# Category-conditioned gated feed-forward with integer-coded activations and weights, plus residual

A Trainium2 kernel in raw Bass, and a series of changes to it. Each change is traced through the code, then its result is given.

TensorE multiplies each batch of x by the conditioning matrix that SP fetches for its category, DVE adds the bias, and the result is turned into integer codes split into two f16 parts. Gate and up products then run as 2 × 8 chunks of 12 tiles through six PSUM banks; ACT copies the tiles into `stage`, DVE takes their maxima, and the pieces go to DRAM scratch. Later phases reload 32 pieces of 1536 columns through small rings, ACT and Pool form sigmoid codes, DVE forms the gated codes and the maxima of their products with up, and the down product adds the residual x. One SBUF arena is reused under many names at fixed offsets, so buffers of different phases share bytes. Only counting semaphores, such as tile_done, step_done, umag_made and max_used, order the engines.

## The inputs

The reference program's inputs, by name, type and shape:

~~~text
x: float32 [32, 128, 512]
itok_B_0_63: int32 [32]
L0_cond_W: float32 [64, 512, 512]
L0_cond_b: float32 [64, 512]
L0_ffn_w_gate: float32 [1536, 512]
L0_ffn_w_up: float32 [1536, 512]
L0_ffn_w_down: float32 [512, 1536]
~~~

## The kernel

This version passes the check below. Parts that the changes do not touch are left out, as marked.

~~~python
from contextlib import ExitStack
import concourse.bass as bass
from concourse import mybir
B, S, H = 32, 128, 512
CATS = 64
INNER = 1536
BLOCK = 32
P = 128
CHUNK = 512
CHUNKS = B * S // CHUNK
BPC = CHUNK // S
KH = H // P
NT = INNER // P
ROW = NT * CHUNK
PIECE_TILES = 3
PIECE = PIECE_TILES * CHUNK
Q = NT // PIECE_TILES
PIECES = Q * CHUNKS
WCOLS = INNER * H // P
WBLOCKS = WCOLS // BLOCK
TILE_BLOCKS = 512 // BLOCK
SLICES = 3
WSLICES = WCOLS // 512
BANKS = 6
FIRST_STEPS, LOOP_STEPS = 8, 6
HALF = 5
ACT_STEPS = (11, 11, 10)
GSLOTS = 3
CSLOTS = 4
USLOTS = 6
MAG_SLOT = {1: 1, 3: 1, 4: 2, 5: 1}
ACT_QMAX = 32767.0
W_QMAX = 7.0
TINY = 1e-12
ROUND = 1.5 * 2.0 ** 23
ROUND32 = ROUND * 32
RMAX = bass.bass_isa.ReduceOp.max
def adaln_ffn(nc, x, cats, cond_w, cond_b, w_gate, w_up, w_down, out):
    f32, f16, i16 = mybir.dt.float32, mybir.dt.float16, mybir.dt.int16
    i32, u16, bf16 = mybir.dt.int32, mybir.dt.uint16, mybir.dt.bfloat16
    ALU, ACT, AX = mybir.AluOpType, mybir.ActivationFunctionType, mybir.AxisListType
    gate_dram = nc.dram_tensor("gate_scratch", (PIECES, P, PIECE), f32, kind="Internal").ap()
    up_dram = nc.dram_tensor("up_scratch", (PIECES, P, PIECE), f32, kind="Internal").ap()
    gcode_dram = nc.dram_tensor("gate_code_scratch", (PIECES, P, PIECE), i16, kind="Internal").ap()
    ctx = ExitStack()
    with ctx:
        arena = ctx.enter_context(nc.sbuf_tensor("arena", [P, 207 * 1024], mybir.dt.uint8))
        base = nc.sbuf_base - 207 * 1024
        def place(name, offset, shape, dt):
            return nc.alloc_sbuf_tensor_at(name, [P] + shape, dt, offset=base + offset)
        K = 1024
        wt_gate = place("wt_gate", 0, [2, KH, INNER], f16)
        gate_ring = place("gate_ring", 0, [GSLOTS, PIECE], f32)
        cond_head = place("cond_head", 24 * K, [CHUNKS - 1, KH, CHUNK], f32)
        xq_head = place("xq_head", 24 * K, [CHUNKS - 1, 2, KH, CHUNK], f16)
        bias_rows = place("bias_rows", 80 * K, [H], f32)
        onehot = place("onehot", 82 * K, [B], f32)
        xcode = place("xcode", 84 * K, [KH * CHUNK], i16)
        wd_tile = place("wd_tile", 88 * K, [INNER], f32)
        mag = place("mag", 80 * K, [2, PIECE], i16)
        junk = place("junk", 86 * K, [PIECE], bf16)
        neg = place("neg", 89 * K, [PIECE], i16)
        act_codes = place("act_codes", 0, [PIECES, PIECE], i16)
        wt_up = place("wt_up", 96 * K, [2, KH, INNER], f16)
        wt_down = place("wt_down", 120 * K, [2, NT, H], f16)
        w_ring = place("w_ring", 96 * K, [BPC, KH, H], f32)
        x_ring = place("x_ring", 128 * K, [BPC, H], f32)
        xt = place("xt", 136 * K, [2, KH, S], f32)
        R = 144 * K
        wf = place("wf", R, [WSLICES, 512], f32)
        ws = place("ws", R + 24 * K, [SLICES, 512], f32)
        wparts = place("wparts", R + 30 * K, [SLICES, 2, 512], f16)
        stage = place("stage", R + 36 * K, [2, PIECE_TILES, CHUNK], f32)
        code_ring = place("code_ring", R, [CSLOTS, PIECE], i16)
        sig = place("sig", R + 12 * K, [2, PIECE], f32)
        sigq = place("sigq", R + 24 * K, [2, PIECE], u16)
        cond_last = place("cond_last", R + 48 * K, [1, KH, CHUNK], f32)
        xq_last = place("xq_last", R + 48 * K, [1, 2, KH, CHUNK], f16)
        up_head = place("up_head", 96 * K, [USLOTS - 2, PIECE], f32)
        up_tail = place("up_tail", R + 36 * K, [2, PIECE], f32)
        umag = place("umag", R, [2, PIECE], i16)
        pmag = place("pmag", R + 6 * K, [3, PIECE], i16)
        pjunk = place("pjunk", R + 15 * K, [2, PIECE], bf16)
        pneg = place("pneg", R + 21 * K, [PIECE], i16)
        o_parts = [place("o_parts0", 96 * K, [2, NT, CHUNK], f16), place("o_parts1", R, [2, NT, CHUNK], f16)]
        up_again = place("up_again", R + 24 * K, [2, PIECE], f32)
        ucode = place("ucode", R + 36 * K, [2, PIECE], i16)
        ocode = place("ocode", R + 42 * K, [2, PIECE], i16)
        x_res = place("x_res", R + 48 * K, [2, H], f32)
        y_out = place("y_out", R + 52 * K, [2, H], f32)
        C = R + 56 * K
        wstep = place("wstep", C, [3, WBLOCKS], f32)
        wrecip = place("wrecip", C + 2304, [3, WBLOCKS], f32)
        ident32 = place("ident32", C + 4608, [P], f32)
        ident16 = place("ident16", C + 5120, [P], f16)
        bias = place("bias", C + 5376, [B, KH], f32)
        cat_f = place("cat_f", C + 5888, [B], f32)
        cat_row = place("cat_row", C + 6016, [B], i32)
        part_i = place("part_i", C + 6144, [1], i32)
        part_f = place("part_f", C + 6176, [1], f32)
        cond_max = place("cond_max", C + 6208, [CHUNKS + 1], f32)
        tile_max = place("tile_max", C + 6272, [2, PIECES + 1], f32)
        p_max = place("p_max", C + 6560, [2, FIRST_STEPS], f32)
        o_max = place("o_max", C + 6624, [2, USLOTS], f32)
        NS = 48
        scal = place("scal", C + 6688, [NS], f32)
        cat_id = place("cat_id", C + 6880, [B], i32)
        assert C + 7008 <= 207 * K
        def cond_chunk_at(i):
            last = isinstance(i, int) and i == CHUNKS - 1
            return cond_last[:, 0:1, :, :] if last else cond_head[:, bass.ds(i, 1), :, :]
        def xq_at(i, part):
            last = isinstance(i, int) and i == CHUNKS - 1
            return xq_last[:, 0:1, part, :, :] if last else xq_head[:, bass.ds(i, 1), part, :, :]
        def act_piece(n):
            return act_codes[:, bass.ds(n, 1), :].rearrange("p a n -> p (a n)")
        def up_slot(s):
            return up_head[:, s, :] if s < USLOTS - 2 else up_tail[:, s - USLOTS + 2, :]
        def gate_step(i, u):
            if isinstance(i, int) and i == 0:
                return u, u % GSLOTS, u // GSLOTS
            lead = FIRST_STEPS - LOOP_STEPS
            return LOOP_STEPS * i + lead + u, (lead + u) % GSLOTS, LOOP_STEPS // GSLOTS * i + (lead + u) // GSLOTS
        def steps_of(i):
            return FIRST_STEPS if isinstance(i, int) and i == 0 else LOOP_STEPS
        names = iter(range(NS))
        def scalar_column():
            n = next(names)
            return scal[:, n:n + 1]
        psum = [ctx.enter_context(nc.psum_tensor(f"bank{n}", [P, CHUNK], f32)) for n in range(6)]
        wt_bank = ctx.enter_context(nc.psum_tensor("wt_bank", [P, 2, KH, P], f16))
        bias_bank = ctx.enter_context(nc.psum_tensor("bias_bank", [P, 512], f32))
        def sem(name):
            return ctx.enter_context(nc.semaphore(name))
        idx_in, bias_in, wgate_in, wup_in = sem("idx_in"), sem("bias_in"), sem("wgate_in"), sem("wup_in")
        w_in = [sem(f"w_in{n}") for n in range(BPC)]
        x_in = [sem(f"x_in{n}") for n in range(BPC)]
        consts, idents = sem("consts"), sem("idents")
        onehot_made, bias_summed, bias_ready = sem("onehot_made"), sem("bias_summed"), sem("bias_ready")
        x_turned, x_copied = sem("x_turned"), sem("x_copied")
        cond_done, cond_copied = sem("cond_done"), sem("cond_copied")
        w_scaled, w_rounded, w_stepped = sem("w_scaled"), sem("w_rounded"), sem("w_stepped")
        w_high, w_low, w_turned, wt_ready = sem("w_high"), sem("w_low"), sem("w_turned"), sem("wt_ready")
        wscale_ready = sem("wscale_ready")
        wblocks_maxed = sem("wblocks_maxed")
        wdown_tile_in, wdown_maxed = sem("wdown_tile_in"), sem("wdown_maxed")
        wdown_in = [sem(f"wdown_in{m}") for m in range(KH)]
        xcode_made, xhigh_made, xq_ready = sem("xcode_made"), sem("xhigh_made"), sem("xq_ready")
        tile_done, tile_copied, piece_maxed = sem("tile_done"), sem("tile_copied"), sem("piece_maxed")
        part_maxed = sem("part_maxed")
        stage_out = [sem(f"stage_out{n}") for n in range(2)]
        gate_in = [sem(f"gate_in{n}") for n in range(GSLOTS)]
        gcode_out = [sem(f"gcode_out{n}") for n in range(GSLOTS)]
        gcode_in = [sem(f"gcode_in{n}") for n in range(CSLOTS)]
        code_made, sig_made, sigq_pool, sigq_made = sem("code_made"), sem("sig_made"), sem("sigq_pool"), sem("sigq_made")
        neg_made, mag_made, mag_act, step_done = sem("neg_made"), sem("mag_made"), sem("mag_act"), sem("step_done")
        up_in = [sem(f"up_in{n}") for n in range(USLOTS)]
        umag_made, pmag_made, pmag_act, max_used = sem("umag_made"), sem("pmag_made"), sem("pmag_act"), sem("max_used")
        up_again_in = [sem(f"up_again_in{n}") for n in range(2)]
        ucode_made, prod_used = sem("ucode_made"), sem("prod_used")
        ocode_made, ohigh_made, o_ready = sem("ocode_made"), sem("ohigh_made"), sem("o_ready")
        xres_in = [sem(f"xres_in{n}") for n in range(2)]
        y_out_done = [sem(f"y_out_done{n}") for n in range(2)]
        out_done, y_made = sem("out_done"), sem("y_made")
        p_merged, o_merged = sem("p_merged"), sem("o_merged")
        part_max, all_max = sem("part_max"), sem("all_max")
        scalar_step, scale_ready = sem("scalar_step"), sem("scale_ready")
        pm = [scalar_column() for _ in range(8)]
        am = [scalar_column() for _ in range(8)]
        (WG, COND, WU, WD, GATE, ACTV, UP, PROD) = range(8)
        w_mul = [scalar_column() for _ in range(3)]
        w_div = [scalar_column() for _ in range(3)]
        s_x, k_x = scalar_column(), scalar_column()
        s_g, k_g, s_u, k_u = (scalar_column() for _ in range(4))
        c_p, s_p, k_p = (scalar_column() for _ in range(3))
        c_o, s_o, k_o, k_y = (scalar_column() for _ in range(4))
        tmp = [scalar_column() for _ in range(3)]
        R_X, R_GATE, R_ACT, R_UP, R_PROD = 1, 2, 3, 4, 5
        x_flat = x
        wg_view = w_gate.rearrange("(n p) h -> p n h", p=P)
        wu_view = w_up.rearrange("(n p) h -> p n h", p=P)
        wd_view = w_down.rearrange("(m p) i -> p m i", p=P)
        wf_down = wf[:, :, :].rearrange("p (m j) c -> p m (j c)", m=KH)
        def piece_rows(dram, n):
            return dram[bass.ds(n, 1), :, :].rearrange("a p n -> (a p) n")
        def held(eng, value):
            if not isinstance(value, int):
                eng.compute_val(value)
            return value
        block = ctx.enter_context(nc.Block())
        @block.sync
        def _(sp):
            def load_x_batch(i, r, first):
                b = BPC * i + r
                if not first:
                    turned = held(sp, b - BPC + 1)
                    sp.wait_ge(idx_in, 16)
                    sp.wait_ge(x_turned, turned)
                sp.dma_start(x_ring[:, r, :],
                             x_flat[bass.ds(b, 1), :, :].rearrange("a s d -> (a s) d")).then_inc(x_in[r], 16)
            def load_w_batch(i, r, first):
                b = BPC * i + r
                cat = sp.value_load(cat_id[0:1, bass.ds(b, 1)], min_val=0, max_val=CATS - 1)
                sp.wait_ge(idx_in, 16)
                if not first:
                    sp.wait_ge(cond_done, b - BPC + 1)
                sp.dma_start(w_ring[:, r, :, :],
                             cond_w[bass.ds(cat, 1), :, :].rearrange("a (k p) h -> p (a k) h", p=P))\
                    .then_inc(w_in[r], 16)
# ... lines 210 to 216 left out
            def load_chunk(i, gate_part):
                for r in range(BPC):
                    load_x_batch(i, r, False)
                    load_w_batch(i, r, False)
                    if gate_part is not None and r % 2 == 1:
                        at = SLICES * (gate_part + r // 2)
                        sp.dma_start(wf[:, at:at + SLICES, :], wg_view[:, at:at + SLICES, :]).then_inc(wgate_in, 16)
# ... lines 224 to 237 left out
            def load_gate(n, s):
                sp.dma_start(gate_ring[:, s, :], piece_rows(gate_dram, n)).then_inc(gate_in[s], 16)
            def gate_codes(i, last):
                for u in range(steps_of(i)):
                    n, s, _ = gate_step(i, u)
                    made = held(sp, n + 1)
                    sp.wait_ge(idx_in, 16)
                    sp.wait_ge(code_made, made)
                    sp.dma_start(piece_rows(gcode_dram, n), code_ring[:, s, :]).then_inc(gcode_out[s], 16)
                    if not last or u < LOOP_STEPS - GSLOTS:
                        load_gate(n + GSLOTS, s)
            sp.wait_ge(stage_out[0], 16 * PIECES // 2)
# ... lines 250 to 257 left out
            def load_codes(n, s):
                sp.dma_start(code_ring[:, s, :], piece_rows(gcode_dram, n)).then_inc(gcode_in[s], 16)
            sp.wait_ge(step_done, PIECES)
            for s in range(GSLOTS):
                sp.wait_ge(gcode_out[s], 16 * ((PIECES - s + GSLOTS - 1) // GSLOTS))
            for s in range(CSLOTS):
                load_codes(s, s)
            with sp.Fori(1, PIECES // CSLOTS) as turn:
                for s in range(CSLOTS):
                    used = held(sp, PIECES + CSLOTS * turn + s - CSLOTS + 1)
                    sp.wait_ge(idx_in, 16)
                    sp.wait_ge(step_done, used)
                    load_codes(CSLOTS * turn + s, s)
            def load_up(n, s):
                sp.dma_start(up_slot(s), piece_rows(up_dram, n)).then_inc(up_in[s], 16)
            for n in range(2):
                sp.wait_ge(stage_out[n], 16 * (PIECES - 1))
            sp.wait_ge(tile_done, 2 * NT * CHUNKS)
            for s in range(USLOTS - 2):
                load_up(s, s)
            for n in range(2):
                sp.wait_ge(stage_out[n], 16 * PIECES)
            for s in range(USLOTS - 2, USLOTS):
                sp.wait_ge(umag_made, s - USLOTS + 3)
                load_up(s, s)
            with sp.Fori(1, (PIECES - 2) // USLOTS) as turn:
                for s in range(USLOTS):
                    used = held(sp, 2 + USLOTS * turn + s - USLOTS + 1)
                    sp.wait_ge(idx_in, 16)
                    sp.wait_ge(umag_made, used)
                    load_up(USLOTS * turn + s, s)
            def load_again(n, q):
                sp.dma_start(up_again[:, q % 2, :], piece_rows(up_dram, n)).then_inc(up_again_in[q % 2], 16)
            def load_x(b, r):
                sp.dma_start(x_res[:, r % 2, :], x_flat[bass.ds(b, 1), :, :].rearrange("a s d -> (a s) d"))\
                    .then_inc(xres_in[r % 2], 16)
            sp.wait_ge(step_done, 2 * PIECES)
            for q in range(2):
                load_again(q, q)
                load_x(q, q)
            for q in range(Q):
                sp.wait_ge(prod_used, q + 1)
                load_again(q + 2, q)
            def finish_chunk(i, pairs_left, last):
                for r in range(BPC):
                    if r < pairs_left:
                        used = held(sp, Q * i + Q + r + 1)
                        sp.wait_ge(idx_in, 16)
                        sp.wait_ge(prod_used, used)
                        load_again(Q * i + Q + r + 2, r)
                    made = held(sp, BPC * i + r + 1)
                    sp.wait_ge(idx_in, 16)
                    sp.wait_ge(y_made, made)
                    sp.dma_start(out[bass.ds(BPC * i + r, 1), :, :].rearrange("a s h -> (a s) h"),
                                 y_out[:, r % 2, :]).then_inc(y_out_done[r % 2], 16)
                    if not last or r < 2:
                        load_x(BPC * i + r + 2, r)
            with sp.Fori(0, CHUNKS - 2) as i:
                finish_chunk(i, BPC, False)
            finish_chunk(CHUNKS - 2, 2, False)
            finish_chunk(CHUNKS - 1, 0, True)
            for r in range(2):
                sp.wait_ge(y_out_done[r], 16 * B // 2)
        @block.gpsimd
        def _(pool):
            nc.gpsimd.iota(part_i[:, :], pattern=[[0, 1]], base=0, channel_multiplier=1).then_inc(consts, 1)
            nc.gpsimd.memset(ident32[:, :], 0.0).then_inc(idents, 1)
            nc.gpsimd.memset(ident16[:, :], 0.0).then_inc(idents, 1)
            pool.wait_ge(idents, 2)
            for ident in (ident32, ident16):
                nc.gpsimd.affine_select(out=ident[:, :], in_=ident[:, :], compare_op=ALU.not_equal, fill=1.0,
                                        base=0, pattern=[[-1, P]], channel_multiplier=1).then_inc(idents, 1)
            def over_partitions(which):
                pool.wait_ge(part_max, which + 1)
                nc.gpsimd.partition_all_reduce(am[which], pm[which], P, RMAX).then_inc(all_max, 1)
            for which in (WG, COND, WU, WD, GATE):
                over_partitions(which)
            def codes(i):
                first = isinstance(i, int) and i == 0
                for u in range(steps_of(i)):
                    n, s, turn = gate_step(i, u)
                    loaded, stored = held(pool, 16 * turn + 16), held(pool, 16 * turn)
                    read = held(pool, n - GSLOTS + 1)
                    pool.wait_ge(scale_ready, R_GATE)
                    pool.wait_ge(gate_in[s], loaded)
                    if not first or u >= GSLOTS:
                        pool.wait_ge(gcode_out[s], stored)
                        pool.wait_ge(step_done, read)
                    nc.gpsimd.tensor_scalar(code_ring[:, s, :], gate_ring[:, s, :], k_g, 0.0,
                                            ALU.mult, ALU.add).then_inc(code_made, 1)
                    if u % 2 == 1 and not (first and u == 1):
                        sigmoid_code(n - 2, first and u == 3)
            def sigmoid_code(n, first):
                made, used = held(pool, n + 1), held(pool, n - 1)
                pool.wait_ge(scale_ready, R_GATE)
                pool.wait_ge(sig_made, made)
                if not first:
                    pool.wait_ge(step_done, used)
                nc.gpsimd.tensor_scalar(sigq[:, 1, :], sig[:, 1, :], 65536.0, 65535.0,
                                        ALU.mult, ALU.min).then_inc(sigq_pool, 1)
            pool.wait_ge(scale_ready, R_GATE)
            codes(0)
            with pool.Fori(1, HALF) as i:
                codes(i)
            sigmoid_code(PIECES - 1, False)
            over_partitions(ACTV)
            with pool.Fori(0, PIECES // 2) as pair:
                for s in range(2):
                    made, used = held(pool, PIECES + 2 * pair + s + 1), held(pool, PIECES + 2 * pair + s - 1)
                    pool.wait_ge(scale_ready, R_ACT)
                    pool.wait_ge(sig_made, made)
                    pool.wait_ge(step_done, used)
                    nc.gpsimd.tensor_scalar(sigq[:, s, :], sig[:, s, :], 65536.0, 65535.0,
                                            ALU.mult, ALU.min).then_inc(sigq_pool, 1)
            over_partitions(UP)
            over_partitions(PROD)
        @block.scalar
        def _(act):
            act.dma_start(cat_row[0:CATS, :], cats.rearrange("(a n) -> a n", a=1).to_broadcast([CATS, B]))\
                .then_inc(bias_in, 16)
            act.dma_start(bias_rows[0:CATS, :], cond_b).then_inc(bias_in, 16)
            def copy_xt(i, r, first):
                b = BPC * i + r
                act.wait_ge(x_turned, b + 1)
                if not first or r >= 2:
                    act.wait_ge(cond_done, b - 1)
                nc.scalar.activation(xt[:, r % 2, :, :], psum[4 + r % 2][:, :].rearrange("p (k s) -> p k s", k=KH),
                                     ACT.Copy).then_inc(x_copied, 1)
            def high_part(w, it, j, first):
                n = WSLICES * w + SLICES * it + j
                act.wait_ge(w_stepped, n + 1)
                if not first:
                    act.wait_ge(w_turned, n - SLICES + 1)
                nc.scalar.activation(wparts[:, j, 0, :], ws[:, j, :], ACT.Copy, scale=w_mul[w])\
                    .then_inc(w_high, 1)
            def copy_wt(w, it, j):
                n = WSLICES * w + SLICES * it + j
                act.wait_ge(w_turned, n + 1)
                if w < 2:
                    dst = (wt_gate, wt_up)[w][:, :, :, bass.ds((SLICES * it + j) * P, P)]
                else:
                    dst = wt_down[:, :, 4 * j:4 * j + 4, bass.ds(it * P, P)]
                nc.scalar.activation(dst, wt_bank[:, :, :, :], ACT.Copy).then_inc(wt_ready, 1)
# ... lines 401 to 416 left out
            def copy_tile(i, n, first, dram, side):
                q, t = n // PIECE_TILES, NT * i + n
                done = 16 * (Q // 2) * i + 16 * (q // 2)
                if n % PIECE_TILES == 0 and (not first or q >= 2):
                    act.wait_ge(stage_out[q % 2], done)
                    act.wait_ge(piece_maxed, Q * i + q - 1)
                act.wait_ge(tile_done, t + 1)
                nc.scalar.activation(stage[:, q % 2, n % PIECE_TILES, :], psum[n % BANKS][:, :], ACT.Copy)\
                    .then_inc(tile_copied, 1)
                if n % PIECE_TILES == PIECE_TILES - 1:
                    act.wait_ge(tile_copied, t + 1)
                    act.dma_start(piece_rows(dram, Q * i + q - side * PIECES),
                                  stage[:, q % 2, :, :].rearrange("p t c -> p (t c)")).then_inc(stage_out[q % 2], 16)
            def gate_chunk(i, first, w, late):
                it = i if w == 1 else i - 4
# ... lines 432 to 453 left out
            def sigmoid(i, u):
                n, s, _ = gate_step(i, u)
                act.wait_ge(code_made, n + 1)
                if not (isinstance(i, int) and i == 0 and u < 2):
                    act.wait_ge(step_done, n - 1)
                nc.scalar.activation(sig[:, u % 2, :], code_ring[:, s, :], ACT.Sigmoid, scale=s_g)\
                    .then_inc(sig_made, 1)
                if u % 2 == 1:
                    nc.scalar.activation(mag[:, 1, :], code_ring[:, s, :], ACT.Abs).then_inc(mag_act, 1)
# ... lines 463 to 475 left out
            for c, count in enumerate(ACT_STEPS):
                for t in range(NT):
                    copy_tile(CHUNKS + HALF + c, t, False, up_dram, 1)
                    if t < count:
                        act.wait_ge(gcode_in[n % CSLOTS], 16 * (n // CSLOTS) + 16)
                        if n < 2:
                            act.wait_ge(step_done, PIECES + n - 1)
                        else:
                            act.wait_ge(sigq_pool, PIECES // 2 + n - 1)
                        nc.scalar.activation(sig[:, n % 2, :], code_ring[:, n % CSLOTS, :], ACT.Sigmoid, scale=s_g)\
                            .then_inc(sig_made, 1)
                        n += 1
            def up_magnitude(src, k, piece):
                nc.scalar.activation(umag[:, k % 2, :], src, ACT.Abs, scale=k_u).then_inc(umag_made, 1)
                if k in MAG_SLOT:
                    nc.scalar.activation(pmag[:, MAG_SLOT[k], :], act_piece(piece), ACT.Abs).then_inc(pmag_act, 1)
            def up_magnitudes(turn):
                for v in range(USLOTS):
                    used, loaded = held(act, USLOTS * turn + v + 1), held(act, 16 * turn + 16)
                    act.wait_ge(scale_ready, R_UP)
                    act.wait_ge(up_in[v], loaded)
                    act.wait_ge(max_used, used)
                    up_magnitude(up_slot(v), v, USLOTS * turn + v)
            act.wait_ge(step_done, 2 * PIECES)
            act.wait_ge(scale_ready, R_UP)
            for k in range(2):
                up_magnitude(stage[:, k, :, :].rearrange("p t c -> p (t c)"), k, PIECES - 2 + k)
            with act.Fori(0, (PIECES - 2) // USLOTS) as turn:
                up_magnitudes(turn)
            def up_codes(i, first):
                for q in range(Q):
                    act.wait_ge(up_again_in[q % 2], 32 * i + (16 if q < 2 else 32))
                    if not first or q >= 2:
                        act.wait_ge(prod_used, Q * i + q - 1)
                    nc.scalar.activation(ucode[:, q % 2, :], up_again[:, q % 2, :], ACT.Copy, scale=k_u)\
                        .then_inc(ucode_made, 1)
            act.wait_ge(umag_made, PIECES)
            up_codes(0, True)
            with act.Fori(1, CHUNKS) as i:
                up_codes(i, False)
        @block.tensor
        def _(pe):
            pe.wait_ge(idents, 4)
            def turn_x(i, r, first):
                b = BPC * i + r
                pe.wait_ge(x_in[r], 16 * i + 16)
                if not first or r >= 2:
                    pe.wait_ge(x_copied, b - 1)
                for k in range(KH):
                    mm = nc.tensor.transpose(psum[4 + r % 2][:, k * S:(k + 1) * S],
                                             x_ring[:, r, k * P:(k + 1) * P], ident32[:, :])
                mm.then_inc(x_turned, 1)
            def cond_matmul(i, r, first):
                b = BPC * i + r
                pe.wait_ge(x_copied, b + 1)
                pe.wait_ge(w_in[r], 16 * i + 16)
                if not first:
                    pe.wait_ge(cond_copied, b - BPC + 1)
                for m in range(KH):
                    for k in range(KH):
                        mm = nc.tensor.matmul(psum[r][:, m * S:(m + 1) * S], w_ring[:, r, k, m * P:(m + 1) * P],
                                              xt[:, r % 2, k, :], start=(k == 0), stop=(k == KH - 1))
                mm.then_inc(cond_done, 1)
            def turn_w(w, it, j, first):
                n = WSLICES * w + SLICES * it + j
                pe.wait_ge(w_low, n + 1)
                if not first:
                    pe.wait_ge(wt_ready, n)
                for h in range(2):
# ... lines 545 to 547 left out
            def cond_chunk(i, first, last, weights):
                for r in range(BPC):
                    if r < BPC - 1:
                        turn_x(i, r + 1, first)
                    elif not last:
                        turn_x(i + 1, 0, False)
                    cond_matmul(i, r, first)
# ... lines 555 to 569 left out
            def tile_matmul(i, c, n, wt, first):
                t = NT * i + n
                if not first or n >= BANKS:
                    pe.wait_ge(tile_copied, t - BANKS + 1)
                bank = psum[n % BANKS]
# ... lines 575 to 583 left out
            def gate_chunk(i, w, late):
                it = i if w == 1 else i - 4
                first = isinstance(i, int) and i == 0
                if not first:
                    pe.wait_ge(xq_ready, KH + i)
                for n in range(NT):
                    tile_matmul(i, i, n, wt_gate, first)
                    if late and n >= NT - SLICES:
                        turn_w(w, it, n - NT + SLICES, False)
                    if not late and n % 4 == 3:
                        turn_w(w, it, n // 4, False)
            pe.wait_ge(wt_ready, WSLICES)
# ... lines 596 to 607 left out
            def down_products(h, r, k):
                o_hi, o_lo = (o_parts[h][:, part, k, r * P:(r + 1) * P] for part in range(2))
                nc.tensor.matmul(psum[r][:, :], o_hi, wt_down[:, 0, k, :], start=(k == 0), stop=False)
                nc.tensor.matmul(psum[r][:, :], o_hi, wt_down[:, 1, k, :], start=False, stop=False)
                return nc.tensor.matmul(psum[r][:, :], o_lo, wt_down[:, 0, k, :], start=False, stop=(k == NT - 1))
            def down_chunk(i, h):
                for r in range(BPC):
                    pe.wait_ge(y_made, BPC * i + r - BPC + 1)
                    for k in range(NT):
                        if r == 0 and k % PIECE_TILES == 0:
                            pe.wait_ge(o_ready, Q * i + k // PIECE_TILES + 1)
                        mm = down_products(h, r, k)
                    mm.then_inc(out_done, 1)
# ... lines 621 to 633 left out
        def _(dve):
            steps = [0]
            def link(ins):
                steps[0] += 1
                ins.then_inc(scalar_step, 1)
                dve.wait_ge(scalar_step, steps[0])
            V = nc.vector
# ... lines 641 to 646 left out
            def weight_steps(w, which):
                link(V.tensor_scalar(wstep[:, w, :], wstep[:, w, :], 1.0 / W_QMAX, TINY, ALU.mult, ALU.max))
                link(V.reciprocal(wrecip[:, w, :], wstep[:, w, :]))
                V.tensor_reduce(pm[which], wstep[:, w, :], AX.X, ALU.max).then_inc(part_max, 1)
# ... lines 651 to 662 left out
            def blocks(a, w, it, j):
                at = (SLICES * it + j) * TILE_BLOCKS
                return a[:, w, bass.ds(at, TILE_BLOCKS)].unsqueeze(2).to_broadcast([P, TILE_BLOCKS, BLOCK])
# ... lines 666 to 674 left out
            def low_part(w, it, j):
                n = WSLICES * w + SLICES * it + j
                dve.wait_ge(w_high, n + 1)
                V.scalar_tensor_tensor(out=wparts[:, j, 1, :], in0=ws[:, j, :], scalar=w_mul[w], in1=wparts[:, j, 0, :],
                                       op0=ALU.mult, op1=ALU.subtract).then_inc(w_low, 1)
            def add_bias(i, r):
                b = BPC * i + r
                dve.wait_ge(cond_done, b + 1)
                V.tensor_tensor(cond_chunk_at(i)[:, :, :, r * S:(r + 1) * S].rearrange("p a k s -> p (a k) s"),
                                psum[r][:, :].rearrange("p (k s) -> p k s", k=KH),
                                bias[:, bass.ds(b, 1), :].rearrange("p a k -> p (a k)").unsqueeze(2).to_broadcast([P, KH, S]),
                                ALU.add).then_inc(cond_copied, 1)
# ... lines 687 to 702 left out
            def gate_blocks(m):
                dve.wait_ge(wgate_in, 16 * m + 16)
                part = WBLOCKS // KH
                V.tensor_reduce(wstep[:, 0, m * part:(m + 1) * part],
                                wf[:, SLICES * m:SLICES * (m + 1), :].rearrange("p n (g e) -> p (n g) e", e=BLOCK),
                                AX.X, ALU.max, apply_absolute_value=True).then_inc(wblocks_maxed, 1)
            def after_chunk_3(r):
                if r == 0:
                    gate_blocks(3)
                if r == 1:
                    dve.wait_ge(wblocks_maxed, KH)
                    weight_steps(0, WG)
                if r == 3:
                    weight_scale(0, WG)
# ... lines 717 to 721 left out
            def last_max(r):
                if r >= BPC - 2:
                    dve.wait_ge(cond_copied, B - BPC + r + 1)
                    old = (BPC - 1) * S
                    cols = slice(0, old) if r == BPC - 2 else slice(old, CHUNK)
                    at = CHUNKS - 1 if r == BPC - 2 else CHUNKS
                    link(V.tensor_reduce(cond_max[:, at:at + 1], cond_last[:, 0, :, cols], AX.XY, ALU.max,
                                         apply_absolute_value=True))
# ... lines 730 to 749 left out
            def x_codes(i):
                whole = cond_chunk_at(i).rearrange("p a k s -> p (a k s)")
                V.tensor_scalar(xcode[:, :], whole, k_x, None, ALU.mult).then_inc(xcode_made, 1)
                dve.wait_ge(xcode_made, i + 1)
                split_codes(i)
            def piece_max(i, q, side):
                dve.wait_ge(tile_copied, NT * (CHUNKS * side + i) + PIECE_TILES * (q + 1))
                V.tensor_reduce(tile_max[:, side, bass.ds(Q * i + q, 1)], stage[:, q % 2, :, :].rearrange("p t c -> p (t c)"),
                                AX.X, ALU.max, apply_absolute_value=True).then_inc(piece_maxed, 1)
            def last_piece_max(side):
                for n, (a, b) in enumerate(((0, PIECE_TILES - 1), (PIECE_TILES - 1, PIECE_TILES))):
                    dve.wait_ge(tile_copied, NT * CHUNKS * (side + 1) - PIECE_TILES + b)
                    V.tensor_reduce(tile_max[:, side, PIECES - 1 + n:PIECES + n],
                                    stage[:, 1, a:b, :].rearrange("p t c -> p (t c)"),
                                    AX.X, ALU.max, apply_absolute_value=True)\
                        .then_inc(piece_maxed if n else part_maxed, 1)
            def down_blocks(i):
                dve.wait_ge(wdown_tile_in, 16 * i + 16)
                V.tensor_reduce(wstep[:, 2, bass.ds(i * (WBLOCKS // KH), WBLOCKS // KH)],
                                wd_tile[:, :].rearrange("p (g e) -> p g e", e=BLOCK),
                                AX.X, ALU.max, apply_absolute_value=True).then_inc(wdown_maxed, 1)
            def gate_chunk(i, w):
                it = i if w == 1 else i - 4
                last = isinstance(i, int) and i == CHUNKS - 1
                if not last:
                    x_codes(i + 1)
                for q in range(Q):
# ... lines 777 to 824 left out
            def step_from_max(which, values, unit, step, factor):
                V.tensor_reduce(pm[which], values, AX.X, ALU.max).then_inc(part_max, 1)
                dve.wait_ge(all_max, which + 1)
                link(V.tensor_scalar(tmp[0], am[which], unit, 1.0 / ACT_QMAX, ALU.mult, ALU.mult))
                link(V.tensor_scalar(step, tmp[0], TINY, None, ALU.max))
                link(V.reciprocal(tmp[1], step))
                V.tensor_scalar(factor, tmp[1], unit, None, ALU.mult).then_inc(scale_ready, 1)
# ... lines 832 to 839 left out
            def magnitude(dst, src, negative, done, count):
                V.tensor_scalar(negative, src, -1.0, None, ALU.mult).then_inc(neg_made, 1)
                dve.wait_ge(neg_made, count + 1)
                V.tensor_tensor(dst, src, negative, ALU.max).then_inc(done, 1)
            def max_step(i, u):
# ... lines 845 to 857 left out
                else:
                    dve.wait_ge(mag_act, pair)
                    dve.wait_ge(sigq_pool, pair)
                if not (first and u == 0):
                    dve.wait_ge(step_done, done)
                V.tensor_tensor_reduce(junk[:, :], mag[:, u % 2, :], sigq[:, u % 2, :], 1.0, 0.0, ALU.mult, ALU.max,
                                       p_max[:, 0, u:u + 1]).then_inc(step_done, 1)
            def act_step(n):
                used = -(-(3 * K * (n + 1) - 24 * K) // (8 * K))
                if used > 0:
                    dve.wait_ge(tile_done, NT * (CHUNKS + min(used, CHUNKS - 1)))
                dve.wait_ge(sigq_pool, PIECES // 2 + n + 1)
                V.scalar_tensor_tensor(out=act_piece(n), in0=code_ring[:, n % CSLOTS, :], scalar=k_p,
                                       in1=sigq[:, n % 2, :], op0=ALU.mult, op1=ALU.mult).then_inc(step_done, 1)
            link(V.memset(p_max[:, 1, :], 0.0))
            def up_chunk_max(i):
                u = 0
                for q, count in enumerate((2, 2, 2, 2) if steps_of(i) == FIRST_STEPS else (1, 2, 1, 2)):
# ... lines 876 to 878 left out
                    piece_max(i, q, 1)
                dve.wait_ge(step_done, gate_step(i, u)[0])
                V.tensor_tensor(p_max[:, 1, :], p_max[:, 1, :], p_max[:, 0, :], ALU.max).then_inc(p_merged, 1)
                dve.wait_ge(p_merged, i + 1)
# ... lines 883 to 889 left out
            for c, count in enumerate(ACT_STEPS):
                last = c == len(ACT_STEPS) - 1
                for q in range(Q):
# ... lines 893 to 895 left out
                    if last and q == Q - 1:
                        dve.wait_ge(step_done, 2 * PIECES)
                        magnitude(pmag[:, 0, :], act_piece(PIECES - 2), pneg[:, :], pmag_made, PIECES // 2)
                        last_piece_max(1)
                    else:
# ... lines 901 to 906 left out
            def product_max(v, at, done, umag_count, pmag_sem, pmag_count, first):
                dve.wait_ge(scale_ready, R_UP)
                dve.wait_ge(pmag_sem, pmag_count)
                dve.wait_ge(umag_made, umag_count)
                if not first:
                    dve.wait_ge(max_used, done)
                V.tensor_tensor_reduce(pjunk[:, v % 2, :], pmag[:, at, :], umag[:, v % 2, :], 1.0, 0.0,
                                       ALU.mult, ALU.max, o_max[:, 0, v:v + 1]).then_inc(max_used, 1)
            def merge(count, turn):
                dve.wait_ge(max_used, count)
                V.tensor_tensor(o_max[:, 1, :], o_max[:, 1, :], o_max[:, 0, :], ALU.max).then_inc(o_merged, 1)
                dve.wait_ge(o_merged, turn)
# ... lines 919 to 922 left out
            with dve.Fori(0, (PIECES - 2) // USLOTS) as turn:
                for v in range(USLOTS):
# ... lines 925 to 928 left out
                    else:
                        at, made, count = 0, pmag_made, 2 * turn + v // 2 + 2
                        magnitude(pmag[:, 0, :], act_piece(k - 2), pneg[:, :], pmag_made,
                                  PIECES // 2 + 2 * turn + v // 2 + 1)
                    product_max(v, at, done, umag_count, made, held(dve, count), False)
# ... lines 934 to 938 left out
            def product_codes(i, q, h, first):
# ... lines 940 to 945 left out
                dve.wait_ge(prod_used, n + 1)
                if not first and q == 0:
                    dve.wait_ge(out_done, BPC * (i - 1))
                V.tensor_scalar(high, ocode[:, q % 2, :], ROUND32, ROUND32, ALU.add, ALU.subtract)\
# ... lines 950 to 952 left out
            def finish_tile(i, r, first):
                dve.wait_ge(out_done, BPC * i + r + 1)
                dve.wait_ge(xres_in[r % 2], 32 * i + (16 if r < 2 else 32))
                if not first or r >= 2:
                    dve.wait_ge(y_out_done[r % 2], 32 * i + (0 if r < 2 else 16))
                V.scalar_tensor_tensor(out=y_out[:, r % 2, :], in0=psum[r][:, :], scalar=k_y, in1=x_res[:, r % 2, :],
                                       op0=ALU.mult, op1=ALU.add).then_inc(y_made, 1)
# ... lines 960 to 972 left out
_INS = ['x', 'itok_B_0_63', 'L0_cond_W', 'L0_cond_b', 'L0_ffn_w_gate', 'L0_ffn_w_up', 'L0_ffn_w_down']
_OUTS = [((B, S, H), 'float32')]
def kernel(**inputs):
# ... lines 976 to 981 left out
    for name in _INS:
        a = _np.ascontiguousarray(inputs[name])
        arrays[f"in_{name}_dram"] = a
        args.append(nc.dram_tensor(f"in_{name}_dram", a.shape, _mybir.dt.from_np(a.dtype), kind="ExternalInput").ap())
    for i, (shape, dtype) in enumerate(_OUTS):
        dt = _mybir.dt.from_np(_np.dtype(dtype))
        args.append(nc.dram_tensor(f"out_{i}_dram", shape, dt, kind="ExternalOutput").ap())
# ... lines 989 to 993 left out
~~~

## The check

Each version is built for the chip and then run in the instruction-level simulator with its race detector on. The run must end, and the outputs must be finite and agree with the reference within bounds. A version can fail by a data race (a PSUM bank conflict among them), a semaphore race, a deadlock, NaN or inf, wrong values, a read of memory that it has not written, or a refusal by the build. The simulator fills memory that was never written with NaN and refuses most reads of bytes that still belong to an earlier tile.

## Change 1, to the kernel above

~~~diff
--- before.py
+++ after.py
@@ -80,8 +80,8 @@
         up_tail = place("up_tail", R + 36 * K, [2, PIECE], f32)
         umag = place("umag", R, [2, PIECE], i16)
         pmag = place("pmag", R + 6 * K, [3, PIECE], i16)
-        pjunk = place("pjunk", R + 15 * K, [2, PIECE], bf16)
-        pneg = place("pneg", R + 21 * K, [PIECE], i16)
+        pjunk = place("pjunk", R + 18 * K, [2, PIECE], bf16)
+        pneg = place("pneg", R + 48 * K, [PIECE], i16)
         o_parts = [place("o_parts0", 96 * K, [2, NT, CHUNK], f16), place("o_parts1", R, [2, NT, CHUNK], f16)]
         up_again = place("up_again", R + 24 * K, [2, PIECE], f32)
         ucode = place("ucode", R + 36 * K, [2, PIECE], i16)
@@ -294,6 +294,8 @@
             sp.wait_ge(step_done, 2 * PIECES)
             for q in range(2):
                 load_again(q, q)
+            sp.wait_ge(max_used, PIECES)
+            for q in range(2):
                 load_x(q, q)
             for q in range(Q):
                 sp.wait_ge(prod_used, q + 1)
@@ -499,7 +501,7 @@
             act.wait_ge(step_done, 2 * PIECES)
             act.wait_ge(scale_ready, R_UP)
             for k in range(2):
-                up_magnitude(stage[:, k, :, :].rearrange("p t c -> p (t c)"), k, PIECES - 2 + k)
+                up_magnitude(up_tail[:, k, :], k, PIECES - 2 + k)
             with act.Fori(0, (PIECES - 2) // USLOTS) as turn:
                 up_magnitudes(turn)
             def up_codes(i, first):
~~~

The change moves pjunk and pneg to other offsets, makes SP wait for max_used to reach PIECES before its first load_x, and has ACT read the first two magnitudes through up_tail instead of stage. Two things are to be checked: whether x_res is loaded only after the last read of pneg, and whether every TensorE read of xq_last is over before pneg is first written.

`x_res` covers R + 48 K to R + 52 K, and `pneg` now covers R + 48 K to R + 51 K. Inside `magnitude`, `V.tensor_tensor(dst, src, negative, ALU.max)` reads it and increments pmag_made. The last such call is turn 4, v = 2; its `product_max` waits for pmag_made at 8 + 1 + 2 = 11 and then increments max_used. `sp.wait_ge(max_used, PIECES)` thus puts `load_x` behind every read of `pneg`.

`xq_last` also starts at R + 48 K and holds x chunk 7, the operand of the last up chunk, tiles 180 to 191. DVE first writes `pneg` right after `dve.wait_ge(step_done, 2 * PIECES)`. Increment 64 is `act_step(31)`, which waits for sigq_pool at 48. Pool's code there waits for sig_made at 64, and ACT issues that sigmoid at c = 2, t = 9, after `copy_tile` waited for tile_done at 190.

Tiles n = 10 and n = 11 lie beyond that chain. `last_piece_max(1)`, with its waits for tile_copied at 191 and 192, stands after the write, so DVE overwrites codes that TensorE may still be streaming.

Verdict: it fails with a data race.

Result: the version failed with a data race.

~~~text
RaceCondition: Single-core race (core 0)
WRITE(pneg_80) without proper synchronization with prior op READ(xq_last_74) which is PE instruction #3227, but this WRITE is only synchronized with PE instructions through #3212.
Prior Instruction I-4398 :  PE Matmult out=[dt.float32@bank5_set:[[512, 128], [1, 512]]] in=[dt.float16@xq_last_74_set:[[4096, 128], [1, 512]], dt.float16@wt_up_61_set+7552:[[12288, 128], [1, 128]]] start_tensor_calc=False stop_tensor_calc=False tile_size=(128, 128) tile_position=(0, 0) 
[cut]
~~~

## Change 2, to the kernel above

~~~diff
--- before.py
+++ after.py
@@ -80,8 +80,8 @@
         up_tail = place("up_tail", R + 36 * K, [2, PIECE], f32)
         umag = place("umag", R, [2, PIECE], i16)
         pmag = place("pmag", R + 6 * K, [3, PIECE], i16)
-        pjunk = place("pjunk", R + 15 * K, [2, PIECE], bf16)
-        pneg = place("pneg", R + 21 * K, [PIECE], i16)
+        pjunk = place("pjunk", R + 18 * K, [2, PIECE], bf16)
+        pneg = place("pneg", R + 48 * K, [PIECE], i16)
         o_parts = [place("o_parts0", 96 * K, [2, NT, CHUNK], f16), place("o_parts1", R, [2, NT, CHUNK], f16)]
         up_again = place("up_again", R + 24 * K, [2, PIECE], f32)
         ucode = place("ucode", R + 36 * K, [2, PIECE], i16)
@@ -294,6 +294,8 @@
             sp.wait_ge(step_done, 2 * PIECES)
             for q in range(2):
                 load_again(q, q)
+            sp.wait_ge(max_used, PIECES)
+            for q in range(2):
                 load_x(q, q)
             for q in range(Q):
                 sp.wait_ge(prod_used, q + 1)
@@ -499,7 +501,7 @@
             act.wait_ge(step_done, 2 * PIECES)
             act.wait_ge(scale_ready, R_UP)
             for k in range(2):
-                up_magnitude(stage[:, k, :, :].rearrange("p t c -> p (t c)"), k, PIECES - 2 + k)
+                up_magnitude(up_tail[:, k, :], k, PIECES - 2 + k)
             with act.Fori(0, (PIECES - 2) // USLOTS) as turn:
                 up_magnitudes(turn)
             def up_codes(i, first):
@@ -509,7 +511,6 @@
                         act.wait_ge(prod_used, Q * i + q - 1)
                     nc.scalar.activation(ucode[:, q % 2, :], up_again[:, q % 2, :], ACT.Copy, scale=k_u)\
                         .then_inc(ucode_made, 1)
-            act.wait_ge(umag_made, PIECES)
             up_codes(0, True)
             with act.Fori(1, CHUNKS) as i:
                 up_codes(i, False)
~~~

The change relocates pjunk and pneg, adds a max_used wait before load_x, reads up_tail in place of stage, and drops ACT's umag_made wait before up_codes. Two things are to be checked: whether TensorE's reads of xq_last end before pneg is first written, and whether ACT's last read of up_tail slot 0 is ordered before ucode is written over it.

`xq_last` occupies R + 48 K to R + 56 K, and `pneg` now takes its first 3 K. TensorE needs x chunk 7 there for up tiles 180 to 191. DVE's first write of `pneg` stands between `dve.wait_ge(step_done, 2 * PIECES)` and `last_piece_max(1)`. Going back from step_done 64: `act_step(31)` waits for sigq_pool at 48, Pool for sig_made at 64, and ACT issues that sigmoid at c = 2, t = 9, behind tile_done at 190. The last two tiles, n = 10 and n = 11, are outside the chain, so the write races with their reads.

`ucode` and slot 0 of `up_tail` share R + 36 K to R + 42 K. ACT's last read of the slot is magnitude 31, at turn 4, v = 4. Its next wait, max_used at 30, covers magnitude 30, and the first write in `up_codes(0, True)` adds only `up_again_in[0]` at 16, a load that SP issues before its new max_used wait. This is a second unordered overwrite. ACT reaches it only through max_used counts from products that DVE issues after writing `pneg`, so the `pneg` race is met first.

Verdict: it fails with a data race.

Result: the version failed with a data race.

~~~text
RaceCondition: Single-core race (core 0)
WRITE(pneg_80) without proper synchronization with prior op READ(xq_last_74) which is PE instruction #3227, but this WRITE is only synchronized with PE instructions through #3212.
Prior Instruction I-4397 :  PE Matmult out=[dt.float32@bank5_set:[[512, 128], [1, 512]]] in=[dt.float16@xq_last_74_set:[[4096, 128], [1, 512]], dt.float16@wt_up_61_set+7552:[[12288, 128], [1, 128]]] start_tensor_calc=False stop_tensor_calc=False tile_size=(128, 128) tile_position=(0, 0) 
[cut]
~~~

## Change 3, to the kernel above

~~~diff
--- before.py
+++ after.py
@@ -509,7 +509,6 @@
                         act.wait_ge(prod_used, Q * i + q - 1)
                     nc.scalar.activation(ucode[:, q % 2, :], up_again[:, q % 2, :], ACT.Copy, scale=k_u)\
                         .then_inc(ucode_made, 1)
-            act.wait_ge(umag_made, PIECES)
             up_codes(0, True)
             with act.Fori(1, CHUNKS) as i:
                 up_codes(i, False)
~~~

The change removes ACT's wait for umag_made to reach PIECES, which stood between the last up_magnitudes and the first up_codes. Two things are to be checked: whether ACT's last read of up_tail slot 0 is ordered before up_codes writes ucode over the same bytes, and whether ACT's last read of up_tail slot 1 is ordered before DVE writes ocode there.

`ucode` starts at R + 36 K and is 6 K long, exactly slot 0 of `up_tail`. Slot 0 is v = 4 in `up_magnitudes`, so its last read is turn 4, magnitude 2 + 24 + 5 = 31. ACT's last wait in the loop, at v = 5, asks max_used for 30, and product 30 consumes magnitude 30. `up_codes(0, True)` then waits for `up_again_in[0]` at 16; SP issues that load after step_done 64, its own last loop wait on umag_made being 2 + 24 + 5 - 6 + 1 = 26. Both waits stop short of magnitude 31, so the write of `ucode[:, 0, :]` is unordered with that read.

On a chip three ACTIVATEs of 1536 elements lie between; the Trainium skill's "ScalarE: Activation LUTs" has neighbours overlap by about 93 ns, so only the detector's rule is broken.

Slot 1 shares R + 42 K to R + 48 K with `ocode`; its last read is magnitude 32. DVE's product 32 takes that magnitude behind `dve.wait_ge(umag_made, umag_count)`, and `product_codes` follows the products. Slot 1 is ordered, slot 0 is not.

Verdict: it fails with a data race.

Result: the version failed with a data race.

~~~text
RaceCondition: Single-core race (core 0)
WRITE(ucode_84) without proper synchronization with prior op READ(up_tail_76) which is Activation instruction #492, but this WRITE is only synchronized with Activation instructions through #491.
Prior Instruction I-2155 : ACT Activation wait:S[max_used]>=R[Activation_tmp_2150] out=[dt.int16@umag_77_set:[[3072, 128], [1, 1536]]] in=[dt.float32@up_tail_76_set:[[3072, 128], [1, 1536]], 0, dt.float32@scal_101_set+27:[[48, 128], [1, 1]], 0] func=ActivationFunctionType.Abs  update:S[umag_made]++1
Current Instruction I-2179 : ACT Activation wait:S[up_again_in0]>=16 out=[dt.int16@ucode_84_set:[[3072, 128], [1, 1536]]] in=[dt.float32@up_again_83_set:[[3072, 128], [1, 1536]], 0, dt.float32@scal_101_set+27:[[48, 128], [1, 1]], 0] func=ActivationFunctionType.Copy  update:S[ucode_made]++1
~~~

## Change 4, to the kernel above

~~~diff
--- before.py
+++ after.py
@@ -294,6 +294,8 @@
             sp.wait_ge(step_done, 2 * PIECES)
             for q in range(2):
                 load_again(q, q)
+            sp.wait_ge(max_used, PIECES)
+            for q in range(2):
                 load_x(q, q)
             for q in range(Q):
                 sp.wait_ge(prod_used, q + 1)
~~~

The change splits SP's opening loop so that both load_again calls are issued first, and both load_x calls follow a wait for max_used to reach PIECES. Two things are to be checked: whether max_used reaches PIECES without any transfer that SP issues after this wait, and whether the reordered loads still give up_again_in and xres_in the counts that up_codes and finish_tile wait for.

max_used counts `product_max` calls: two for pieces 30 and 31, then 5 turns of 6, which makes PIECES = 32. Each call waits for scale_ready at R_UP, a pmag count and a umag count. ACT makes the first two magnitudes from `stage` and the other 30 from slots that `load_up` fills. SP has issued all 30 of those loads before this point, 4 + 2 directly and 24 in `sp.Fori(1, (PIECES - 2) // USLOTS)`. The act pieces are resident in `act_codes`. The products therefore finish without `up_again` or `x_res`, and the wait ends.

The two `load_again` calls still give `up_again_in[0]` and `up_again_in[1]` 16 each, which q = 0 and q = 1 of `up_codes(0, True)` ask for. Pieces 2 and 3 follow after prod_used 1 and 2 and bring both to 32, the count for q = 2 and q = 3. The two `load_x` calls give each `xres_in` 16, the count of `finish_tile` for r < 2 at i = 0, and `finish_chunk` adds the next 16 after y_made. The bytes of `x_res` overlap `xq_last`, and SP has already passed `sp.wait_ge(tile_done, 2 * NT * CHUNKS)`, so all TensorE tiles that read it are finished.

Verdict: it passes the check.

Result: the version passed the check.
